# A change to a kernel

A Trainium2 kernel in raw Bass. Each change is traced through the code before it is run; then its result is given, and at the end why.

## The inputs

From the reference program:

~~~python
kernel_name = 'mk_decoder_postln_d2_seqx_r8_69ca25'
~~~

The reference program's inputs, by name, type and shape:

~~~text
x: float32 [4, 256, 256]
ctx_512: float32 [4, 256, 64]
L0_attn_w_q: float32 [256, 2048]
L0_attn_b_q: float32 [2048]
L0_attn_w_k: float32 [256, 2048]
L0_attn_b_k: float32 [2048]
L0_attn_w_v: float32 [256, 2048]
L0_attn_b_v: float32 [2048]
L0_attn_w_o: float32 [2048, 256]
L0_attn_b_o: float32 [256]
L0_xattn_Wq: float32 [64, 64]
L0_xattn_Wk: float32 [64, 64]
L0_xattn_gamma_raw: float32 []
L0_ffn_weight: float32 [256, 256]
L0_ffn_scale: float32 [256]
L0_ffn_expert_masks: float32 [32, 256, 256]
L0_ffn_router_w: float32 [32, 256]
L1_attn_Wq: float32 [256, 2048]
L1_attn_Wk: float32 [256, 512]
L1_attn_Wv: float32 [256, 512]
L1_attn_Wo: float32 [2048, 256]
L1_attn_head_scale: float32 [1, 16, 1, 1]
L1_xattn_W_k: float32 [64, 64]
L1_xattn_b_k: float32 [64]
L1_xattn_ln_gamma: float32 [256]
L1_xattn_ln_beta: float32 [256]
L1_ffn_w_router: float32 [256, 16]
L1_ffn_we1: float32 [16, 256, 128]
L1_ffn_we3: float32 [16, 256, 128]
L1_ffn_we2: float32 [16, 128, 256]
L1_ffn_ws1: float32 [256, 512]
L1_ffn_ws3: float32 [256, 512]
L1_ffn_ws2: float32 [512, 256]
~~~

## The kernel

This version passes the check below. Parts that the changes do not touch are left out, as marked.

~~~python
import concourse.bass as bass
from concourse import mybir
from contextlib import ExitStack
F32 = mybir.dt.float32
F32R = mybir.dt.float32r
BF16 = mybir.dt.bfloat16
ALU = mybir.AluOpType
ACT = mybir.ActivationFunctionType
AX = mybir.AxisListType
P = 128
B, T, D = 4, 256, 256
NT = B * T // P
KC = D // P
NTOK = B * T
HALF = NTOK // 2
BANK = 512
HEADS, DH = 16, 128
GROUP = 4
GROUPS = HEADS // GROUP
# ... lines 20 to 22 left out
DC = 64
# ... lines 24 to 29 left out
HALF_TILES = (range(0, NT // 2), range(NT // 2, NT))
class Count:
    def __init__(self, sem):
        self.sem, self.base, self.n = sem, 0, 0
    def inc(self, instruction):
        instruction.then_inc(self.sem, 1)
# ... lines 36 to 46 left out
def f32(ap):
    return ap.bitcast(F32)
class Chip:
    pass
def decoder(nc, a, out):
# ... lines 52 to 58 stand in the diff
        c.xt_hi, c.xt_lo = sb("xt_hi", [P, KC, NTOK], F32R), sb("xt_lo", [P, KC, NTOK], F32R)
        c.ident = sb("ident", [P, P])
        c.ident_bf = sb("ident_bf", [P, P], BF16)
        c.causal = sb("causal", [P, 2, P], BF16)
        c.sim = sb("sim", [P, NT, T])
        c.thr = sb("thr", [P, NT])
        c.kv = sb("kv", [P, NT, P])
# ... lines 66 to 68 left out
        c.kvt = sb("kvt", [P, NTOK])
# ... lines 70 to 73 left out
        c.rows = sb("rows", [P, 5, D])
        c.small = sb("small", [P, 2, KC * D])
        c.ffn_weight, c.clipped = (c.small[:, i].rearrange("p (k d) -> p k d", k=KC) for i in range(2))
        c.tern = sb("tern", [P, KC, D], BF16)
        c.s_ffn_weight, c.s_rows = c.sem("ffn_weight"), c.sem("rows")
# ... lines 79 to 82 left out
        c.sorted_rows, c.s_blank = nc.dram_tensor("sorted_rows", (CHUNKS * BANK, D), F32, kind="Internal").ap(), c.sem("blank")
        c.less_sq, c.minus_two = sb("less_sq", [P, 1]), sb("minus_two", [P, 1])
        c.raw = {n: sb(f"raw_{n}", [DH, GROUP, D] if n == "o" else [P, KC, GROUP * DH]) for n in "qkvo"}
        c.spare = sb("spare", [P, 4, 2 * BANK])
        c.masks = Masks(c)
# ... lines 88 to 93 stand in the diff
        cross_and_experts(c)
def mm3(nc, out, l_hi, l_lo, r_hi, r_lo, start, stop):
    nc.tensor.matmul(out, l_hi, r_hi, start=start, stop=False)
    nc.tensor.matmul(out, l_hi, r_lo, start=False, stop=False)
    return nc.tensor.matmul(out, l_lo, r_hi, start=False, stop=stop)
LOW = slice(DC, 2 * DC)
# ... lines 100 to 102 left out
        last = nc.tensor.matmul(out, l, r, start=start, stop=not start)
# ... lines 104 to 107 left out
ROW_BO, ROW_SCALE, ROW_GAMMA, ROW_BETA, ROW_BK = range(5)
def setup(c, weights):
    nc, a = c.nc, c.a
    with ExitStack() as ctx:
        sb = lambda name, shape, dt=F32: ctx.enter_context(nc.sbuf_tensor(name, shape, dt))
# ... lines 113 to 118 left out
        r_nat = sb("r_nat", [EXPERTS0, D])
        causal_f = sb("causal_f", [P, P])
        g_raw, g_exp, g_den = sb("g_raw", [P, 1]), sb("g_exp", [P, 1]), sb("g_den", [P, 1])
        s_x = [c.sem(f"su_x{h}") for h in range(2)]
        s_ctx, s_w, s_const, s_bias, s_key_bias = (c.sem(f"su_{n}") for n in ("ctx", "w", "const", "bias", "key_bias"))
        s_idle = c.sem("su_idle")
        s_twice = c.sem("su_twice")
        s_tr = c.sem("su_tr")
        s_hi = c.sem("su_hi")
        s_lo = c.sem("su_lo")
        bank = c.banks
        with nc.Block() as block:
            @block.sync
            def _(sp):
# ... lines 133 to 142 left out
                weights.first_loads(sp)
                sp.dma_start(c.rows[:, ROW_BK, 0:DC], a["L1_xattn_b_k"].partition_broadcast(P)).then_inc(s_key_bias, 16)
                sp.dma_start(c.rows[:, ROW_BK, DC:P], a["L1_xattn_b_k"].partition_broadcast(P)).then_inc(s_key_bias, 16)
# ... lines 146 to 148 left out
                for r, n in ((ROW_BO, "L0_attn_b_o"), (ROW_SCALE, "L0_ffn_scale"), (ROW_GAMMA, "L1_xattn_ln_gamma"), (ROW_BETA, "L1_xattn_ln_beta")):
                    sp.dma_start(c.rows[:, r], a[n].partition_broadcast(P)).then_inc(c.s_rows, 16)
# ... lines 151 to 195 left out
            def _(act):
                hi = Count(s_hi)
                for n in range(4):
                    act.wait_ge(s_tr, 1 + n)
                    k, h = n % 2, n // 2
                    hi.inc(nc.scalar.activation(c.xt_hi[:, k, h * HALF:(h + 1) * HALF], bank[3 + 2 * k + h][:], ACT.Copy))
                for h in range(2):
                    act.wait_ge(s_tr, h + 5)
                    hi.inc(nc.scalar.activation(ctxt_hi[:, h * HALF:(h + 1) * HALF], bank[h][:], ACT.Copy))
                act.wait_ge(s_tr, 7)
                small = bank[2][:, 0:3 * DC].rearrange("k (i n) -> k i n", i=3)
                nc.scalar.activation(wt[:, :, 0], small, ACT.Copy)
                nc.scalar.activation(wt[:, :, 1], small, ACT.Copy)
                nc.scalar.activation(c.bias_t[:], bank[2][:, 192:192 + 3 * HEADS], ACT.Copy)
                hi.inc(nc.scalar.activation(c.rt[:, :, :, 0], again(bank[2][:, 256:256 + KC * EXPERTS0].rearrange("p (k e) -> p k e", k=KC), EXPERTS0), ACT.Copy))
                for i in range(3):
                    for h in range(2):
# ... lines 213 to 215 left out
                        if i < 2:
                            hi.inc(nc.scalar.activation((qt, kt_hi)[i][:, h * HALF:(h + 1) * HALF], b[:], ACT.Copy))
                        else:
                            for j in range(2):
                                batch = slice((2 * h + j) * T, (2 * h + j + 1) * T)
                                last = nc.scalar.activation(c.kvt[:, batch], b[:, j * T:(j + 1) * T], ACT.Copy, accum_out=c.kvt_sum[:, 2 * h + j:2 * h + j + 1])
                            hi.inc(last)
                act.wait_ge(s_const, 16)
                nc.scalar.activation(c.ident_bf[:], c.ident[:], ACT.Copy)
                act.wait_ge(s_bias, 32)
                nc.scalar.activation(c.causal[:, 1], causal_f[:], ACT.Copy)
                g = nc.scalar.activation(g_exp[:], g_raw[:], ACT.Exp, scale=-1.0)
                hi.inc(g)
                for b in range(B):
                    act.wait_ge(s_tr, 16 + b)
                    src = bank[(7, 0, 1, 2)[b]][:].rearrange("p (h n) -> p h n", h=2)
                    nc.scalar.activation(c.sim[:, 2 * b:2 * b + 2], src, ACT.Copy, scale=1.0 / 16)
            @block.vector
            def _(dve):
# ... lines 235 to 251 left out
                small = bank[2][LOW, 0:3 * DC].rearrange("k (i n) -> k i n", i=3)
# ... lines 253 to 288 left out
class AttentionWeights:
# ... lines 290 to 295 left out
        self.width = {"q": GROUP * DH, "k": self.KH * DH, "v": GROUP * DH, "o": GROUP}
    def __enter__(self):
        self.memory = ExitStack()
        sb = lambda name, shape, dt=F32: self.memory.enter_context(self.c.nc.sbuf_tensor(f"a{self.layer}_{name}", shape, dt))
        S = lambda name: self.c.sem(f"a{self.layer}_{name}")
        shape = {n: [P, KC, self.width[n]] for n in "qkv"} | {"o": [DH, GROUP, D]}
        self.raw = {n: self.c.raw[n][:] if n == "o" else self.c.raw[n][:, :, 0:self.width[n]] for n in "qkvo"}
# ... lines 303 to 317 left out
    def load(self, sp, n, g):
        width, at = self.width[n], g % GROUPS * self.width[n]
        part = self.dram[n][:, at:at + width] if n == "o" else self.dram[n][:, :, at:at + width]
        sp.dma_start(self.raw[n][:], part).then_inc(self.s_raw[n], 16)
    def first_loads(self, sp, which="kqvo"):
# ... lines 323 to 329 left out
    def split(self, pool, parts, done):
        nc = self.c.nc
        for hi, lo, raw in parts:
            n = self.own.inc(nc.gpsimd.tensor_tensor(hi, raw, self.c.one[:].unsqueeze(1).broadcast_to(list(raw.shape)), ALU.mult))
        pool.wait_ge(self.own.sem, n)
        for hi, lo, raw in parts:
            last = nc.gpsimd.tensor_tensor(lo, raw, f32(hi), ALU.subtract)
        last.then_inc(done, 1)
    def split_proj(self, pool, s):
        parts = []
        for n, heads in (("k", min(self.KH, 2)), ("q", 2)):
            if (n, 0) in self.units(s):
                pool.wait_ge(self.s_raw[n], (s // STEPS + 1) * 16)
                at = s % STEPS * 2 * DH
                part = slice(at, at + heads * DH)
# ... lines 345 to 354 left out
class Masks:
    PAIRS, RAW = EXPERTS0 // 2, 2
    def __init__(self, c):
# ... lines 358 to 360 left out
        self.raw = [as_pair(flat(c.kv[:])), as_pair(c.kvt[:])]
# ... lines 362 to 365 left out
        self.s_raw = [c.sem(f"mask_raw{i}") for i in range(self.RAW)]
        self.s_spare, self.s_masked = c.sem("mask_spare"), c.sem("masked")
    def load(self, sp, pair):
# ... lines 369 to 372 left out
        for e in range(2):
            sp.dma_start(self.raw[pair % self.RAW][:, e], self.c.a["L0_ffn_expert_masks"][2 * pair + e].rearrange("(k p) i -> p k i", p=P)).then_inc(self.s_raw[pair % self.RAW], 16)
    def mask(self, pool, pair):
        pool.wait_ge(self.s_raw[pair % self.RAW], (pair // self.RAW + 1) * 32)
        wide = self.c.tern[:].unsqueeze(1).broadcast_to([P, 2, KC, D])
        self.nc.gpsimd.tensor_tensor(self.masked[pair], self.raw[pair % self.RAW], wide, ALU.mult).then_inc(self.s_masked, 1)
# ... lines 379 to 404 left out
def attention(c, layer, weights):
# ... lines 406 to 422 left out
    with ExitStack() as ctx:
        sb = lambda name, shape, dt=F32: ctx.enter_context(nc.sbuf_tensor(f"a{layer}_{name}", shape, dt))
# ... lines 425 to 439 left out
        S = lambda name: c.sem(f"a{layer}_{name}")
# ... lines 441 to 459 left out
        with nc.Block() as block:
# ... lines 461 to 481 left out
            def _(pool):
# ... lines 483 to 547 left out
                else:
                    pool.wait_ge(c.s_rows, 4 * 16)
                    nc.gpsimd.tensor_tensor(c.x[:], c.x[:], c.rows[:, ROW_BO].unsqueeze(1).broadcast_to([P, NT, D]), ALU.add).then_inc(s_residual, 1)
# ... lines 551 to 566 left out
            def _(pe):
# ... lines 568 to 601 left out
                def scores(s):
# ... lines 603 to 608 left out
                    for b in range(B):
                        j, row = b // 2, b % 2 * T
                        i, at, width = scores_bank(b, 0)
                        last = nc.tensor.matmul(c.banks[i][:, at:at + width], queries[:, j, row:row + P], keys[:, j % keys.shape[1], row:row + width], start=True, stop=True)
                    last.then_inc(s_scores, 1)
                    for b in range(B):
                        j, row = b // 2, b % 2 * T
                        i, at, width = scores_bank(b, 1)
# ... lines 617 to 620 left out
                def transposes(s, banks):
                    for slot in range(4 * banks.start, 4 * banks.stop):
# ... lines 623 to 628 left out
                        i, at, width = scores_bank(b, min(j, 1))
# ... lines 630 to 723 left out
            def _(act):
                def exps(s):
                    for q in range(2):
                        for b in range(B):
                            i, at, width = scores_bank(b, q)
# ... lines 729 to 731 left out
                            nc.scalar.activation(probs[s % 2][:, i, at:at + width], c.banks[i][:, at:at + width], ACT.Exp, bias=neg_peak[:, n:n + 1], scale=-1.0,
                                                 accum_out=row_sum[:, s % 2, n:n + 1]).then_inc(s_exp, 1)
                def pt(s):
                    for i in range(3):
                        act.wait_ge(s_pt, 3 * s + i + 1)
                        nc.scalar.activation(probs_t[:, i * BANK:(i + 1) * BANK], c.banks[3 + (3 * s + i) % 2][:], ACT.Copy).then_inc(s_pt_free, 1)
# ... lines 738 to 747 left out
                def norm(s):
                    for i in range(3):
                        act.wait_ge(s_inv, 3 * s + i + 1)
                        n, rows = rows_of(i)
                        width = BANK // rows
                        for r in range(rows):
                            part = probs[s % 2][:, i, r * width:(r + 1) * width]
# ... lines 755 to 760 left out
                def first_values(tiles):
                    for t in tiles:
                        act.wait_ge(s_v, t + 1)
                        src = c.banks[3 + t % 2] if rope else ring_bank("v", 0, t)
                        nc.scalar.activation(vals[0][:, t], src[:], ACT.Copy).then_inc(s_vals, 1)
                if rope:
                    act.wait_ge(s_table, 48)
                    nc.scalar.activation(cos[:], cos[:], ACT.Copy, scale=SCALE ** 0.5).then_inc(s_turns, 1)
                    nc.scalar.activation(sin[:], sin[:], ACT.Copy, scale=SCALE ** 0.5).then_inc(s_turns, 1)
# ... lines 770 to 789 left out
            def _(dve):
                def proj(s, u):
# ... lines 792 to 795 left out
                    if rope:
# ... lines 797 to 800 left out
                        nc.vector.tensor_tensor(two(along[:, n % 2]), two(bank[:]), many(cos[:], P), ALU.mult)
                        for to, at in ((0, HALF_BLOCK), (HALF_BLOCK, 0)):
                            last = nc.vector.tensor_tensor(two(across[to:to + HALF_BLOCK, n % 2]), two(bank[at:at + HALF_BLOCK]),
                                                           many(sin[at:at + HALF_BLOCK], HALF_BLOCK), ALU.mult)
                        last.then_inc(s_taken, 1)
                    else:
                        head = head_of(s, j) + (0 if what == "q" else HEADS)
                        bias = c.bias_t[:, head:head + 1]
                        if what == "q":
                            last = nc.vector.tensor_scalar(queries[:, j], bank[:], bias, SCALE, ALU.add, ALU.mult)
# ... lines 811 to 816 left out
                def peaks(s):
                    for i in range(3):
                        dve.wait_ge(s_scores, 3 * s + i + 1)
                        n, rows = rows_of(i)
                        width = BANK // rows
                        mask = c.causal[:, 2 - width // P:].rearrange("p m k -> p (m k)")
                        for r in range(rows):
                            part = c.banks[i][:, r * width:(r + 1) * width]
                            last = nc.vector.tensor_tensor_reduce(part, part, mask, -1.0, 3e38, ALU.add, ALU.min, neg_peak[:, n + r:n + r + 1])
                        last.then_inc(s_peak, 1)
                def inverses(s):
                    for i in range(3):
                        n, rows = rows_of(i)
                        dve.wait_ge(s_exp, s * NT + n + rows)
                        nc.vector.reciprocal(row_inv[:, s % 2, n:n + rows], row_sum[:, s % 2, n:n + rows]).then_inc(s_inv, 1)
                def pv(s):
                    for j in range(2):
                        dve.wait_ge(s_ot_hi, 2 * s + j + 1)
                        head = head_of(s, j)
                        if rope:
                            factor, op = scale_row[:, head:head + 1], ALU.mult
# ... lines 838 to 842 left out
                def output(g, u, bank):
                    dve.wait_ge(s_o, g * 2 + u + 1)
                    t = g * STEPS // PASS_STEPS * (NT // 2) + 2 * u
                    rows = c.x[:, t:t + 2].rearrange("p t n -> p (t n)")
                    nc.vector.tensor_tensor(rows, rows, bank[:], ALU.add).then_inc(s_taken, 1)
# ... lines 848 to 863 left out
                def keep(tiles):
                    for half in range(2):
                        dve.wait_ge(s_tanh, half + 1)
                        nc.vector.tensor_scalar(doubled[half], doubled[half], 1.0, c.quarter[:], ALU.add, ALU.mult)
                    dve.drain()
                    for t in tiles:
                        last = nc.vector.scalar_tensor_tensor(c.sim[:, t], c.sim[:, t], c.thr[:, t:t + 1], doubled[t // 4][:, t % 4 * T:(t % 4 + 1) * T],
                                                              ALU.is_ge, ALU.mult)
                    last.then_inc(s_kept, 1)
                def symmetric():
                    for b in range(B):
                        dve.wait_ge(s_kept_t, b + 1)
                        rows = c.sim[:, 2 * b:2 * b + 2].rearrange("p t n -> p (t n)")
                        nc.vector.tensor_tensor(rows, rows, c.banks[4 + b][:], ALU.add)
# ... lines 878 to 931 left out
class Norm:
    def __init__(self, c, name, sb, summed=False):
        self.c, self.nc, self.summed = c, c.nc, summed
        if summed:
            self.sums, self.neg_mean = sb(f"{name}_sums", [P, NT]), sb(f"{name}_neg_mean", [P, NT])
            self.s_sum, self.s_mean = c.sem(f"{name}_sum"), c.sem(f"{name}_mean")
        self.stats, self.mv = sb(f"{name}_stats", [P, NT, 6]), sb(f"{name}_mv", [P, NT, 2])
        self.shifted, self.rstd = sb(f"{name}_shifted", [P, NT]), sb(f"{name}_rstd", [P, NT])
        self.s_var, self.s_rstd = c.sem(f"{name}_var"), c.sem(f"{name}_rstd")
    def moments(self, dve, tiles, half):
        for t in HALF_TILES[half]:
            self.nc.vector.bn_stats(self.stats[:, t], tiles(t))
        dve.drain()
        for t in HALF_TILES[half]:
            last = self.nc.vector.bn_aggr(self.mv[:, t], self.stats[:, t])
        last.then_inc(self.s_var, 1)
    def means(self, pool):
        for half in range(2):
            part = slice(HALF_TILES[half].start, HALF_TILES[half].stop)
            pool.wait_ge(self.s_sum, half + 1)
            self.nc.gpsimd.tensor_scalar(self.neg_mean[:, part], self.sums[:, part], -1.0 / D, None, ALU.mult).then_inc(self.s_mean, 1)
    def squares(self, act, scratch):
        for half in range(2):
            act.wait_ge(self.s_mean, half + 1)
            for t in HALF_TILES[half]:
                last = self.nc.scalar.activation(scratch[:, t], self.c.x[:, t], ACT.Square, bias=self.neg_mean[:, t:t + 1], accum_out=self.mv[:, t, 1:2])
            last.then_inc(self.s_var, 1)
    def root(self, pool, half, eps=EPS, factor=1.0, squares=None):
        part = slice(HALF_TILES[half].start, HALF_TILES[half].stop)
        pool.wait_ge(self.s_var, half + 1)
        if squares is None:
            self.nc.gpsimd.tensor_scalar(self.shifted[:, part], self.mv[:, part, 1], eps, factor, ALU.add, ALU.mult)
        else:
            self.nc.gpsimd.tensor_scalar(self.shifted[:, part], self.mv[:, part, 1], 1.0 / squares, eps, ALU.mult, ALU.add)
        pool.drain()
        last = self.nc.gpsimd.tensor_tensor(self.rstd[:, part], self.shifted[:, part], self.c.half_neg[:, part], ALU.pow)
        last.then_inc(self.s_rstd, 1)
    def roots(self, pool, factor=1.0):
        for half in range(2):
            self.root(pool, half, factor=factor, squares=D if self.summed else None)
    def wait(self, dve, half):
        dve.wait_ge(self.s_rstd, half + 1)
    def apply(self, dve, half, s_done):
        self.wait(dve, half)
        for t in HALF_TILES[half]:
            x = self.c.x[:, t]
            mean, op = (self.neg_mean[:, t:t + 1], ALU.add) if self.summed else (self.mv[:, t, 0:1], ALU.subtract)
            self.nc.vector.tensor_scalar(x, x, mean, self.rstd[:, t:t + 1], op, ALU.mult).then_inc(s_done, 1)
class Transposed:
    def __init__(self, c, name, like=None, base=0):
        self.c, self.nc, self.base = c, c.nc, base
        self.s_tr, self.s_hi, self.s_lo = (like.s_tr, like.s_hi, like.s_lo) if like else (c.sem(f"{name}_{n}") for n in ("tr", "hi", "lo"))
# ... lines 984 to 990 left out
    def act(self, act):
        for n, (h, k) in enumerate(self.order):
            act.wait_ge(self.s_tr, self.base + n + 1)
            self.nc.scalar.activation(self.c.xt_hi[:, k, h * HALF:(h + 1) * HALF], self.c.banks[4 + n][:], ACT.Copy).then_inc(self.s_hi, 1)
# ... lines 995 to 999 left out
    def wait(self, pe, half=1):
# ... lines 1001 to 1003 left out
class Router:
    def __init__(self, c, name, sb, w, experts, raw_banks, out, flat=None):
        self.c, self.nc, self.w, self.experts, self.raw_banks, self.out = c, c.nc, w, experts, raw_banks, out
        self.flat = flat if flat is not None else sb(f"{name}_flat", [2 * experts, NTOK])[:]
        self.s_raw, self.s_flat, self.s_logits = (c.sem(f"{name}_{n}") for n in ("raw", "flat", "logits"))
# ... lines 1009 to 1012 left out
        for half, bank in enumerate(self.raw_banks):
# ... lines 1014 to 1027 left out
    def act(self, act):
        for half, bank in enumerate(self.raw_banks):
            act.wait_ge(self.s_raw, half + 1)
            self.nc.scalar.activation(self.flat[:, half * HALF:(half + 1) * HALF], bank[0:2 * self.experts], ACT.Copy).then_inc(self.s_flat, 1)
SLOTS0 = 64
TILES0 = 47
CHUNK = BANK // SLOTS0
CHUNKS = -(-TILES0 // CHUNK)
def graph_and_masked_experts(c, weights):
    nc, a = c.nc, c.a
    PAIRS = EXPERTS0 // 2
    YBANKS, YSTEPS = 4, -(-TILES0 // 2)
    MAGIC = 12582912.0
    with ExitStack() as ctx:
        sb = lambda name, shape, dt=F32: ctx.enter_context(nc.sbuf_tensor(f"b_{name}", shape, dt))
        norm1, norm2, norm3 = (Norm(c, f"b_norm{i}", sb, summed=i == 3) for i in (1, 2, 3))
        turned2 = Transposed(c, "b_turned")
        s_xt, s_xt_hi, s_xt_lo = turned2.s_tr, turned2.s_hi, turned2.s_lo
        XT = 2 * KC
        turned3 = Transposed(c, "b_turned", turned2, XT + CHUNKS * KC)
        router = Router(c, "b_router", sb, c.rt, EXPERTS0, (c.banks[4], c.banks[6]), c.banks[5], flat=c.sim[0:2 * EXPERTS0, 0:NTOK // T].rearrange("p t n -> p (t n)"))
        top = sb("top", [P, NT])
        above, likely, found = (c.sim[:, NT // 2 + i].rearrange("p (t e) -> p t e", t=NT) for i in range(3))
        total, weight = sb("total", [P, NT]), sb("weight", [P, NT])
        numbers, first = sb("numbers", [P, NT, EXPERTS0]), sb("first", [P, NT])
# ... lines 1053 to 1055 left out
        magic = sb("magic", [P, 2])
        place_f, place = sb("place_f", [P, NT]), sb("place", [P, NT], mybir.dt.uint32)
        tile_number, tile_expert = sb("tile_number", [1, TILES0 + 1]), sb("tile_expert", [1, TILES0 + 1])
        column = sb("column", [1, TILES0 + 1], mybir.dt.int32)
        flat_of = lambda ap: ap.rearrange("p t n -> p (t n)")
        masked, s_masked = c.masks.masked, c.masks.s_masked
        w = sb("w", [P, KC, EXPERTS0, D], F32R)
        w_flat = w[:].rearrange("p k e d -> p (k e d)")
        scratch = f32(w[:, 0])
        homes = [c.kvt[:], flat_of(c.kv[:])] + [c.spare[:, i] for i in range(4)]
        sorted_x = [home.rearrange("p (t d) -> p t d", d=D) for home in homes]
        staged = [flat_of(home[0:SLOTS0]) for home in (c.small[:], weights.raw["o"])]
        got = c.sim
        hits = flat_of(c.small[0:1]).bitcast(BF16)[:, 0:TILES0 * EXPERTS0].rearrange("p (j e) -> p j e", e=EXPERTS0)
        y_sorted = nc.dram_tensor("y_sorted", (TILES0 * SLOTS0, D), F32, kind="Internal").ap()
        S = lambda name: c.sem(f"b_{name}")
        LOADED = (range(0, 1), range(1, 3), range(3, CHUNKS))
        load_of = {q: i for i, chunks in enumerate(LOADED) for q in chunks}
        s_numbers, s_turned, s_w = S("numbers"), S("turned"), S("w")
        s_norm2, s_norm3, s_above, s_likely = S("norm2"), S("norm3"), S("above"), S("likely")
        s_chosen, s_rank, s_place, s_column = S("chosen"), S("rank"), S("place"), S("column")
        s_scattered, s_sorted = S("scattered"), [S(f"sorted{i}") for i in range(len(LOADED))]
        s_out, s_y, s_stored = S("out"), S("y"), [S(f"stored{i}") for i in range(2)]
        s_got = [S(f"got{half}") for half in range(2)]
        def chunk_banks(q):
            return c.banks[4 + 2 * (q % 2):6 + 2 * (q % 2)]
        def chunk_cols(q):
            return slice(q % 2 * BANK, (q % 2 + 1) * BANK)
        def tiles_of(m):
            return range(2 * m, min(2 * m + 2, TILES0))
        def slots_of(q):
            return slice(q * BANK, (q + 1) * BANK)
        with nc.Block() as block:
            @block.sync
            def _(sp):
                def store(r):
                    tiles = range(4 * r, min(4 * r + 4, TILES0))
                    sp.wait_ge(s_y, min(2 * r + 2, YSTEPS))
                    rows = slice(tiles.start * SLOTS0, tiles.stop * SLOTS0)
                    sp.dma_start(y_sorted[rows].rearrange("(u p) d -> p u d", p=SLOTS0),
                                 staged[r % 2][:, 0:len(tiles) * D].rearrange("p (u d) -> p u d", d=D)).then_inc(s_stored[r % 2], 16)
                sp.dma_start(numbers[:], a["numbers"]).then_inc(s_numbers, 16)
                sp.wait_ge(s_turned, PAIRS)
                weights.first_loads(sp, "kqv")
                sp.wait_ge(s_scattered, 16 * NT)
                for q in range(CHUNKS):
                    sp.dma_start(sorted_x[q], c.sorted_rows[slots_of(q)].rearrange("(t p) d -> p t d", p=P)).then_inc(s_sorted[load_of[q]], 16)
                for q in range(CHUNKS):
                    for r in range(2 * q, 2 * q + 2):
                        store(r)
                sp.wait_ge(s_stored[1], 16 * CHUNKS)
                weights.load(sp, "o", 0)
            @block.gpsimd
            def _(pool):
                norm1.roots(pool, c.less_sq[:])
                norm2.roots(pool)
                pool.wait_ge(c.s_blank, 16)
                pool.wait_ge(s_place, 1)
                for t in range(NT):
                    nc.gpsimd.indirect_dma_start(c.sorted_rows, bass.IndirectOffsetOnAxis(place[:, t:t + 1], 0), c.x[:, t], None).then_inc(s_scattered, 16)
                pool.wait_ge(s_turned, PAIRS)
                weights.first_splits(pool)
                pool.wait_ge(s_xt, XT + CHUNKS * KC)
                weights.second_splits(pool)
                for i in range(2):
                    pool.wait_ge(s_stored[i], 16 * CHUNKS)
                for t in range(NT):
                    nc.gpsimd.indirect_dma_start(got[:, t], None, y_sorted, bass.IndirectOffsetOnAxis(place[:, t:t + 1], 0)).then_inc(s_got[t // (NT // 2)], 16)
                norm3.means(pool)
                norm3.roots(pool)
            @block.tensor
            def _(pe):
                def turn(pair):
                    pe.wait_ge(s_masked, pair + 1)
                    if pair >= 2:
                        pe.wait_ge(s_w, pair - 1)
                    bank = c.banks[pair % 2][:].bitcast(BF16)
                    for k in range(KC):
                        for e in range(2):
                            for o in range(KC):
                                at = k * 2 * D + e * D + o * P
                                last = nc.tensor.transpose(bank[:, at:at + P], masked[pair][:, e, o, k * P:(k + 1) * P], c.ident_bf[:])
                    last.then_inc(s_turned, 1)
                def rank():
                    pe.wait_ge(s_chosen, 1)
                    out = c.banks[7][:, 0:(NT + 1) * EXPERTS0]
                    nc.tensor.matmul(out, earlier[:], flat_of(chosen[:]), start=True, stop=False)
# ... lines 1143 to 1154 left out
                def products(q):
                    pe.wait_ge(s_xt_lo, XT + KC * (q + 1))
                    first_tile, stop = q * CHUNK, min((q + 1) * CHUNK, TILES0)
                    _, columns = nc.values_load_multi_w_load_instructions(column[0:1, first_tile:first_tile + CHUNK], engines=[mybir.EngineType.PE], min_val=0, max_val=(EXPERTS0 - 1) * D,
                                                                          skip_runtime_bounds_check_because="VectorE counts at least 0 experts and takes at most the last")
                    for j in range(first_tile, stop):
                        m = j // 2
                        if j % 2 == 0 and m >= YBANKS:
                            pe.wait_ge(s_y, m - YBANKS + 1)
                        out = c.banks[m % YBANKS][0:SLOTS0, j % 2 * D:(j % 2 + 1) * D]
                        at = chunk_cols(q).start + j % CHUNK * SLOTS0
                        for k in range(KC):
                            moving = w_flat[:, bass.ds(columns[j - first_tile] + k * EXPERTS0 * D, D)]
                            nc.tensor.matmul(out, c.xt_hi[:, k, at:at + SLOTS0], moving, start=k == 0, stop=False)
                            last = nc.tensor.matmul(out, c.xt_lo[:, k, at:at + SLOTS0], moving, start=False, stop=k == KC - 1)
                        if j == tiles_of(m)[-1]:
                            last.then_inc(s_out, 1)
# ... lines 1172 to 1185 left out
                keep_warm(c, 10)
                pe.wait_ge(s_column, 1)
                pe.wait_ge(s_w, PAIRS)
                turn_chunk(0)
                for q in range(CHUNKS):
                    if q + 1 < CHUNKS:
                        turn_chunk(q + 1)
                    products(q)
                pe.wait_ge(norm3.s_sum, 1)
                keep_warm(c, 15)
                turned3.pe(pe, s_norm3, 4)
                keep_warm(c, 6)
            @block.scalar
            def _(act):
                def copied(pair):
                    act.wait_ge(s_turned, pair + 1)
                    nc.scalar.activation(w[:, :, 2 * pair:2 * pair + 2], c.banks[pair % 2][:].bitcast(BF16).rearrange("p (k e d) -> p k e d", k=KC, e=2), ACT.Copy).then_inc(s_w, 1)
                def high(q):
                    if q >= 2:
                        act.wait_ge(s_out, YBANKS * (q - 1))
                    for k, bank in enumerate(chunk_banks(q)):
                        act.wait_ge(s_xt, XT + KC * q + k + 1)
                        nc.scalar.activation(c.xt_hi[:, k, chunk_cols(q)], bank[:], ACT.Copy).then_inc(s_xt_hi, 1)
                def evict(m):
                    act.wait_ge(s_out, m + 1)
                    r, part = m // 2, m % 2 * BANK
                    if r >= 2:
                        act.wait_ge(s_stored[r % 2], 16 * (r // 2))
                    width = len(tiles_of(m)) * D
                    nc.scalar.activation(staged[r % 2][:, part:part + width], c.banks[m % YBANKS][0:SLOTS0, 0:width], ACT.Copy).then_inc(s_y, 1)
                for pair in range(0, 11):
                    copied(pair)
                turned2.act(act)
                for pair in range(11, 13):
                    copied(pair)
                router.act(act)
                for pair in range(13, PAIRS):
                    copied(pair)
                act.wait_ge(s_above, 1)
                nc.scalar.activation(likely[:], above[:], ACT.Exp).then_inc(s_likely, 1)
                high(0)
                for q in range(CHUNKS):
                    if q + 1 < CHUNKS:
                        high(q + 1)
                    for m in range(YBANKS * q, min(YBANKS * (q + 1), YSTEPS)):
                        evict(m)
                norm3.squares(act, scratch)
                turned3.act(act)
            @block.vector
            def _(dve):
                rows = lambda t: c.x[:, t]
                for half in range(2):
                    norm1.moments(dve, rows, half)
                for half in range(2):
                    norm1.wait(dve, half)
                    for t in HALF_TILES[half]:
                        nc.vector.scalar_tensor_tensor(c.x[:, t], c.x[:, t], norm1.rstd[:, t:t + 1], c.sim[:, t], ALU.mult, ALU.add)
                    dve.drain()
                    norm2.moments(dve, rows, half)
                for half in range(2):
                    norm2.wait(dve, half)
                    for t in HALF_TILES[half]:
                        nc.vector.scalar_tensor_tensor(c.x[:, t], c.x[:, t], norm2.mv[:, t, 0:1], norm2.rstd[:, t:t + 1].broadcast_to([P, D]), ALU.subtract, ALU.mult).then_inc(s_norm2, 1)
# ... lines 1249 to 1257 left out
                nc.vector.tensor_scalar(tile_number[:, EXPERTS0:], numbers[0:1, 0, 0:TILES0 + 1 - EXPERTS0], float(EXPERTS0), None, ALU.add)
# ... lines 1259 to 1267 left out
                nc.vector.scalar_tensor_tensor(found[:], above[:], 0.0, numbers[:], ALU.is_ge, ALU.mult)
# ... lines 1269 to 1276 left out
                nc.vector.tensor_scalar(segments[:], counts, 1.0 / SLOTS0, 0.5 - 0.5 / SLOTS0, ALU.mult, ALU.add)
# ... lines 1278 to 1281 left out
                nc.vector.tensor_tensor_scan(through[:], ones[:], segments[:], 0.0, ALU.mult, ALU.add)
# ... lines 1283 to 1285 left out
                nc.vector.scalar_tensor_tensor(found[:], wide_row(segments[:]), float(SLOTS0), ranks, ALU.mult, ALU.add)
                dve.drain()
                nc.vector.tensor_tensor(found[:], found[:], chosen[:, 0:NT], ALU.mult)
# ... lines 1289 to 1291 left out
                nc.vector.tensor_copy(place[:], place_f[:]).then_inc(s_place, 1)
                nc.vector.tensor_tensor(hits, through[0:1].unsqueeze(1).broadcast_to([1, TILES0, EXPERTS0]),
                                        tile_number[:, 0:TILES0].unsqueeze(2).broadcast_to([1, TILES0, EXPERTS0]), ALU.is_le)
                nc.vector.memset(tile_expert[:, TILES0:], 0.0)
                dve.drain()
                nc.vector.tensor_reduce(tile_expert[:, 0:TILES0], hits, AX.X, ALU.add)
                dve.drain()
                nc.vector.tensor_scalar(tile_expert[:], tile_expert[:], float(EXPERTS0 - 1), float(D), ALU.min, ALU.mult)
                dve.drain()
                nc.vector.tensor_copy(column[:], tile_expert[:]).then_inc(s_column, 1)
                dve.wait_ge(s_likely, 1)
                nc.vector.tensor_reduce(total[:], likely[:], AX.X, ALU.add)
                dve.drain()
                nc.vector.reciprocal(weight[:], total[:])
                for q in range(CHUNKS):
                    for k, bank in enumerate(chunk_banks(q)):
                        dve.wait_ge(s_xt_hi, XT + KC * q + k + 1)
                        nc.vector.tensor_tensor(c.xt_lo[:, k, chunk_cols(q)], bank[:], f32(c.xt_hi[:, k, chunk_cols(q)]), ALU.subtract).then_inc(s_xt_lo, 1)
                for t in range(NT):
                    dve.wait_ge(s_got[t // (NT // 2)], 16 * (NT // 2))
                    nc.vector.tensor_tensor(got[:, t], got[:, t], c.rows[:, ROW_SCALE], ALU.mult)
                    dve.drain()
                    last = nc.vector.scalar_tensor_tensor(c.x[:, t], got[:, t], weight[:, t:t + 1], c.x[:, t], ALU.mult, ALU.add, accum_out=norm3.sums[:, t:t + 1])
                    if t % (NT // 2) == NT // 2 - 1:
                        last.then_inc(norm3.s_sum, 1)
                for half in range(2):
                    norm3.apply(dve, half, s_norm3)
                turned3.dve(dve)
def cross_and_experts(c):
    nc, a = c.nc, c.a
    PIECES = EXPERTS1 + SHARED
    OUT = NT // 2
    with ExitStack() as ctx:
        sb = lambda name, shape, dt=F32: ctx.enter_context(nc.sbuf_tensor(f"d_{name}", shape, dt))
        norm4, norm_s = (Norm(c, f"d_norm{i}", sb) for i in "4s")
        norm5, norm6 = (Norm(c, f"d_norm{i}", sb, summed=True) for i in "56")
        turned4, turned5 = Transposed(c, "d_turned4"), Transposed(c, "d_turned5")
        ot = sb("ot", [P, NTOK], F32R)
        scores, probs = sb("scores", [P, NT, T]), sb("probs", [P, NT, T])
        peak, row_sum, row_inv = sb("peak", [P, NT]), sb("row_sum", [P, NT]), sb("row_inv", [P, NT])
# ... lines 1332 to 1336 left out
        total, weight = sb("total", [P, NT]), sb("weight", [P, NT])
        gate, primed = sb("gate", [P, NT, PIECES]), sb("primed", [P, 1])
        raw = [sb(f"raw{i}", [P, 3, D]) for i in range(2)]
        w_hi, w_lo = ([sb(f"w_{n}{i}", [P, 3, D], F32R) for i in range(2)] for n in ("hi", "lo"))
        silu, act_full = sb("silu", [P, 2, HALF]), [sb(f"h{i}", [HID, NTOK]) for i in range(2)]
        h_hi, h_lo = ([sb(f"h_{n}{i}", [HID, NTOK], F32R) for i in range(2)] for n in ("hi", "lo"))
        S = lambda name: c.sem(f"d_{name}")
        s_wr, s_wr_hi, s_wr_lo = S("wr"), S("wr_hi"), S("wr_lo")
        s_norm4, s_ot, s_ot_hi, s_ot_lo = S("norm4"), S("ot"), S("ot_hi"), S("ot_lo")
        s_sim, s_peak, s_exp, s_norm5 = S("sim"), S("peak"), S("exp"), S("norm5")
        s_weighted = S("weighted")
        SIM, WEIGHTED = (2, 3, 0, 1), (4, 5, 6, 7)
        s_above, s_likely = S("above"), S("likely")
        s_raw_up, s_raw_down = ([S(f"raw_{n}{i}") for i in range(2)] for n in ("up", "down"))
        s_split_up, s_split_down, s_pool = S("split_up"), S("split_down"), S("pool")
        s_up, s_silu, s_h, s_h_hi, s_h_lo = S("up"), S("silu"), S("h"), S("h_hi"), S("h_lo")
        s_out, s_used, s_norm6, s_store = S("out"), S("used"), S("norm6"), S("store")
        with nc.Block() as block:
            @block.sync
            def _(sp):
                sp.dma_start(wr[:], a["L1_ffn_w_router"].rearrange("(k p) e -> p k e", p=P)).then_inc(s_wr, 16)
                def load(j, done, first, third, second):
                    sp.wait_ge(s_split_up, done)
                    sp.dma_start(raw[j][:, 0].rearrange("p (k n) -> p k n", k=KC), first).then_inc(s_raw_up[j], 16)
                    sp.dma_start(raw[j][:, 1].rearrange("p (k n) -> p k n", k=KC), third).then_inc(s_raw_up[j], 16)
                    sp.wait_ge(s_split_down, done)
                    sp.dma_start(raw[j][:, 2], second).then_inc(s_raw_down[j], 16)
                with sp.Fori(0, EXPERTS1 // 2) as i:
                    for j in range(2):
                        one = bass.ds(i * 2 + j, 1)
# ... lines 1367 to 1376 left out
            def _(pool):
# ... lines 1378 to 1381 left out
                for half in range(2):
                    norm_s.root(pool, half, 256 * 1e-6, squares=T)
                norm5.means(pool)
                norm5.roots(pool)
                def split(j, part, done):
                    width = part.stop - part.start
                    n = own.inc(nc.gpsimd.tensor_tensor(w_hi[j][:, part], raw[j][:, part], c.one[:].unsqueeze(1).broadcast_to([P, width, D]), ALU.mult))
                    pool.wait_ge(s_pool, n)
                    nc.gpsimd.tensor_tensor(w_lo[j][:, part], raw[j][:, part], f32(w_hi[j][:, part]), ALU.subtract).then_inc(done, 1)
# ... lines 1391 to 1394 left out
                def split_down(i, j):
                    pool.wait_ge(s_raw_down[j], i * 16 + 16)
                    pool.wait_ge(s_out, i * (2 * OUT) + (j + 1) * OUT)
# ... lines 1398 to 1420 left out
                norm6.means(pool)
                norm6.roots(pool)
            @block.tensor
            def _(pe):
                pe.sem_inc(s_out, 2 * OUT)
# ... lines 1426 to 1428 left out
                for b in range(B):
                    turned4.wait(pe, b // 2)
                    rows = slice(b * T, (b + 1) * T)
                    for k in range(KC):
                        last = mm3(nc, c.banks[b // 2][:, (b % 2) * T:(b % 2 + 1) * T], c.kv_hi[:, 2 * b + k], c.kv_lo[:, 2 * b + k],
                                   c.xt_hi[:, k, rows], c.xt_lo[:, k, rows], k == 0, k == KC - 1)
                    if b % 2:
                        last.then_inc(s_ot, 1)
                for half in range(2):
                    pe.wait_ge(s_ot_lo, half + 1)
                    for hi, lo, banks, s_done in ((c.kvt_hi, c.kvt_lo, SIM, s_sim), (c.kvg_hi, c.kvg_lo, WEIGHTED, s_weighted)):
                        for b in range(2 * half, 2 * half + 2):
                            keys = slice(b * T, (b + 1) * T)
                            for i in range(2):
                                rows = slice(b * T + i * P, b * T + (i + 1) * P)
                                last = mm_stacked(nc, c.banks[banks[b]][:, i * T:(i + 1) * T], ot[:, rows], hi[:, keys], lo[:, keys], False)
                            last.then_inc(s_done, 1)
                pe.wait_ge(norm5.s_sum, 1)
# ... lines 1447 to 1462 left out
                def down(i, j):
                    pe.wait_ge(s_split_down, i * 2 + (j + 3))
                    for u in range(OUT):
# ... lines 1466 to 1471 left out
                        last.then_inc(s_out, 1)
# ... lines 1473 to 1483 left out
            def _(act):
                act.wait_ge(s_wr, 16)
                nc.scalar.activation(wr_split[:, :, :, 0], again(wr[:], EXPERTS1), ACT.Copy).then_inc(s_wr_hi, 1)
                turned4.act(act)
                for h in range(2):
                    act.wait_ge(s_ot, h + 1)
                    nc.scalar.activation(ot[:, h * HALF:(h + 1) * HALF], c.banks[h][:], ACT.Copy).then_inc(s_ot_hi, 1)
# ... lines 1491 to 1495 left out
                for t in range(NT):
                    act.wait_ge(s_peak, t // 4 + 1)
                    nc.scalar.activation(probs[:, t], scores[:, t], ACT.Exp, bias=peak[:, t:t + 1], accum_out=row_sum[:, t:t + 1]).then_inc(s_exp, 1)
# ... lines 1499 to 1503 left out
                def hidden(i, j):
                    for half in range(2):
# ... lines 1506 to 1510 left out
                        nc.scalar.activation(h_hi[j][:, cols], act_full[j][:, cols], ACT.Copy).then_inc(s_h_hi, 1)
# ... lines 1512 to 1517 left out
            def _(dve):
                dve.sem_inc(s_h, 2)
                dve.sem_inc(s_used, OUT)
                rows = lambda t: c.x[:, t]
# ... lines 1522 to 1532 left out
                for half in range(2):
                    part = slice(HALF_TILES[half].start, HALF_TILES[half].stop)
# ... lines 1535 to 1542 left out
                    nc.vector.tensor_scalar(peak[:, part], peak[:, part], -1.0, None, ALU.mult).then_inc(s_peak, 1)
                for half in range(2):
                    part = slice(HALF_TILES[half].start, HALF_TILES[half].stop)
                    dve.wait_ge(s_exp, HALF_TILES[half].stop)
                    nc.vector.reciprocal(row_inv[:, part], row_sum[:, part])
                    dve.drain()
                    for t in HALF_TILES[half]:
                        last = nc.vector.scalar_tensor_tensor(c.x[:, t], probs[:, t], row_inv[:, t:t + 1], c.x[:, t], ALU.mult, ALU.add,
                                                              accum_out=norm5.sums[:, t:t + 1])
                    last.then_inc(norm5.s_sum, 1)
# ... lines 1553 to 1583 left out
                def hidden(i, j):
                    for half in range(2):
# ... lines 1586 to 1588 left out
                        nc.vector.tensor_tensor(act_full[j][:, cols], silu[:, half], c.banks[2 * half + 1][:], ALU.mult).then_inc(s_h, 1)
                def add(i, j, units=range(OUT), norm=None):
                    for u in units:
                        dve.wait_ge(s_out, i * (2 * OUT) + (2 * OUT + j * OUT + u + 1))
                        for t in range(2 * u, 2 * u + 2):
                            g = flat[:, bass.ds(i * 2 + (t * PIECES + j), 1)]
                            last = nc.vector.scalar_tensor_tensor(c.x[:, t], c.banks[4 + u][:, (t % 2) * D:(t % 2 + 1) * D], g, c.x[:, t], ALU.mult, ALU.add,
                                                                  accum_out=norm.sums[:, t:t + 1] if norm else None)
                        if not norm:
                            last.then_inc(s_used, 1)
                        elif u == units[-1]:
                            last.then_inc(norm.s_sum, 1)
# ... lines 1601 to 1645 left out
~~~

## The check

Each version is built for the chip and then run in the instruction-level simulator with its race detector on. The run must end, and the outputs must be finite and agree with the reference within bounds. A version can fail by a data race, a semaphore race, a deadlock, NaN or inf, wrong values, a read of memory that it has not written, or a refusal by the build. The simulator fills memory that was never written with NaN and refuses most reads of bytes that still belong to an earlier tile.

## Change 1, to the kernel above

~~~diff
--- before.py
+++ after.py
@@ -52,7 +52,13 @@
     with ExitStack() as ctx:
         c = Chip()
         c.nc, c.a, c.out = nc, a, out
-        c.sem = lambda name: ctx.enter_context(nc.semaphore(name))
+        c.done = []
+        def sem(name):
+            if name.startswith("su_"):
+                c.done.append(nc.alloc_semaphore(name))
+                return c.done[-1]
+            return ctx.enter_context(nc.semaphore(name))
+        c.sem = sem
         sb = lambda name, shape, dt=F32: ctx.enter_context(nc.sbuf_tensor(name, shape, dt))
         c.banks = [ctx.enter_context(nc.psum_tensor(f"bank{i}", [P, BANK], F32)) for i in range(8)]
         c.x = sb("x", [P, NT, D])
@@ -88,6 +94,7 @@
         with AttentionWeights(c, 0) as weights:
             setup(c, weights)
             attention(c, 0, weights)
+            nc.clear_and_free_semaphores(c.done)
         with AttentionWeights(c, 1) as weights:
             graph_and_masked_experts(c, weights)
             attention(c, 1, weights)
~~~

### Trace

1. The diff has two hunks.
   - Hunk 1 replaces the lambda `c.sem`. A name starting with `su_` now goes to `nc.alloc_semaphore` and is appended to `c.done`; any other name still goes to `ctx.enter_context(nc.semaphore(name))`.
   - Hunk 2 adds `nc.clear_and_free_semaphores(c.done)` after `attention(c, 0, weights)`, still inside the layer 0 `with`. No buffer, bank, shape or index changes.

2. Which semaphores are in `c.done`? In `setup`: `su_x0`, `su_x1`, `su_ctx`, `su_w`, `su_const`, `su_bias`, `su_key_bias`, `su_idle`, `su_twice`, `su_tr`, `su_hi`, `su_lo`. That is twelve from the printed lines. Other printed prefixes are `a0_`, `a1_`, `b_`, `d_`, `mask_`, and bare names such as `rows`, `blank`, `masked`, `ffn_weight`. Names like `b_norm3_sum` start with `b_`, so none is caught by accident. `c.done = []` stands before the first call of `c.sem`, so the list exists.

3. Does anything still use a `su_` handle after the clear? The handles are locals of `setup` (`s_tr`, `s_hi`, `s_const` and the rest). `Transposed` makes its own `s_tr` under `b_turned_tr` and similar names. `c.s_rows` and `c.s_ffn_weight` are separate and are waited later, for example `pool.wait_ge(c.s_rows, 4 * 16)`, but are not in the list. No stale handle is seen in the printed lines.

4. Are the `su_` waits finished when the clear runs? ACT makes its last printed waits in `setup` at `act.wait_ge(s_tr, 16 + b)`, values 16, 17, 18, 19. The clear is emitted after two blocks, `setup` and `attention(0)`. The scratch buffers of `setup` leave its ExitStack and their bytes can go to attention 0, which points to ordering at block ends. With attention 0 between, a late `su_` wait meeting the clear is unlikely. Increments made by `setup` DMAs, such as `s_key_bias` with two printed loads of 16, have waits on omitted lines.

5. What about the numbers after they are freed? Freeing returns them to the allocator while 12 fewer remain live. The next allocations are in `AttentionWeights(c, 1)`, then `b_norm1_var`, `b_norm1_rstd`, `b_norm2_var`, the `b_turned` group, the router's, and `b_numbers` and the others. These can receive the freed numbers under new names. The previous version gave every name its own number until the end of the kernel, so this sharing is new.

6. Is the clear ordered before the new owner's first use? The clear is an instruction on some engine, outside any block. The added line has no barrier or wait after it, and the next block begins with none in the printed code.
   - VectorE starts with `norm1.moments(dve, rows, 0)`, whose `last.then_inc(self.s_var, 1)` waits for nothing before it.
   - Sync starts with `sp.dma_start(numbers[:], a["numbers"]).then_inc(s_numbers, 16)`, also without a wait.
   - GpSimd starts with `norm1.roots`, at `pool.wait_ge(self.s_var, 1)`.

7. By hand: suppose `b_norm1_var` holds the number of a former `su_` semaphore, say `su_hi`, whose final value is above ten. If VectorE increments before the clear, the count is wiped; if the wait `>= 1` is evaluated on an engine other than the clearing one, the old value satisfies it. Even if the clear sits on GpSimd ahead of that wait, VectorE's increment is not ordered after the clear. The architecture page of the Trainium skill states that each engine has its own instruction stream and that engines synchronize only through semaphores. Queue order on one engine therefore does not close this.

8. Could a block end close it? A barrier at the end of attention 0 lies before the clear, not after it. The next block end is after the whole of `graph_and_masked_experts`. The `with` exit of the first `AttentionWeights` shows only a memory stack. Whether the builder's helper contains its own barrier, and which freed numbers are handed out first, is not visible.

9. Memory and legality: no tile moves and no engine operand changes. Semaphore demand falls, so space is not a concern.

10. Forecast: the clear is well after the old waits, but nothing printed orders it before the first increments under reused numbers. The likely first failure is a semaphore race over a clear and an unordered increment or wait. The doubt is whether the numbers are reused promptly or the helper synchronizes itself.

Verdict before the run: it fails with a semaphore race (chance of passing: 39 in 100).

### Result

The version failed with a semaphore race.

~~~text
SemaphoreRace: DVE (I-5374) increments semaphore 124:b_norm1_var from 0 to 1 but is not ordered after Pool (I-3924), which cleared it: on hardware the increment may land before that and be discarded.
~~~

## Trying a fix

Step 6 found this fault: Pool's clear (I-3924) is unordered with the DVE increment (I-5374) of `b_norm1_var`, which took freed number 124. Every other engine must wait until Pool has cleared, through a semaphore allocated before the numbers are freed.

~~~diff
--- before.py
+++ after.py
@@ -95,5 +95,23 @@
             setup(c, weights)
             attention(c, 0, weights)
+            s_cleared = c.sem("cleared")
             nc.clear_and_free_semaphores(c.done)
+            with nc.Block() as block:
+                @block.gpsimd
+                def _(pool):
+                    pool.drain()
+                    pool.sem_inc(s_cleared, 1)
+                @block.sync
+                def _(sp):
+                    sp.wait_ge(s_cleared, 1)
+                @block.tensor
+                def _(pe):
+                    pe.wait_ge(s_cleared, 1)
+                @block.scalar
+                def _(act):
+                    act.wait_ge(s_cleared, 1)
+                @block.vector
+                def _(dve):
+                    dve.wait_ge(s_cleared, 1)
         with AttentionWeights(c, 1) as weights:
             graph_and_masked_experts(c, weights)
~~~

Pool drains and increments `cleared` behind its clear; Sync, TensorE, ScalarE and VectorE cannot reach a reused number before that count. Allocating it before the free keeps it off a stale number. One live semaphore is added against at least twelve freed. The remaining risks are a later fault with another freed number that this message hid, or the builder's treatment of so small a block; both seem minor. Chance of passing: 85 in 100.

The patched version passed the check.

The run confirms that ordering the other engines after Pool's clear removes the race, and no second fault showed; the patched version was not run on a chip. The patch cures the fault and keeps the mid-kernel free. The `numbers` load and `norm1.moments` now wait for the clear. The message names only VectorE's increment, so it does not show that every other engine must wait; the waits on Sync, TensorE and ScalarE guard other numbers that may have been reused. No run tested `pool.drain()`, the waits or the block's end apart.

## Why change 1 failed

The deciding rule is the message's: an increment made for the new owner must be ordered after the clear of the same semaphore, or it may be discarded. The architecture page of the Trainium skill adds that engines synchronize only through semaphores. Before the change, no clear stood between the layers and `norm1` had a number of its own, so its first increment needed no wait.

A chip could be harmed too: with the increment wiped, `pool.wait_ge(self.s_var, half + 1)` may never be met for the second half, and GpSimd would hang. This was not run; VectorE's earlier work in that block may make the bad order rare.

The trace in hindsight. The forecast was right. Steps 5 to 7 decided it and hold. Step 7's example was `b_norm1_var` itself, with the clear on GpSimd as one case; the message confirms both. Its guess of `su_hi` as the former owner stays open, since the message gives only the number. The doubts of step 10, prompt reuse and a helper that synchronizes itself, are settled: the number was reused, and the helper did not order VectorE after its clear. Step 4 leaned on block ends and left-out waits, and step 8 left the helper open. Step 8 also says what the `with` exit shows, but the code of that exit is left out; `self.memory = ExitStack()` in `__enter__` is printed.

To carry over. When semaphores are cleared and freed in mid-kernel, find which later names can receive the numbers and check that every increment under a new name, on whichever engine, is ordered after the clear, directly or through other waits, and so is every wait that the old count could satisfy.
